# A change to a kernel

A Trainium2 kernel in raw Bass. Each change is traced through the code before it is run; then its result is given, and at the end why.

## The inputs

From the reference program:

~~~python
kernel_name = 'mk_gnn_resnorm_d2_gnn_r32_375d34'
~~~

The reference program's inputs, by name, type and shape:

~~~text
x: float32 [3125, 256]
src: int32 [53125]
dst: int32 [53125]
edge_weight: float32 [53125]
L0_gnn_W_self: float32 [3, 256, 256]
L0_gnn_W_neigh: float32 [3, 256, 256]
L0_gnn_bias: float32 [3, 256]
~~~

## The kernel

This version passes the check below. Parts that the changes do not touch are left out, as marked.

~~~python
from contextlib import ExitStack
import concourse.bass as bass
from concourse import mybir
ALU = mybir.AluOpType
ACT = mybir.ActivationFunctionType
AX = mybir.AxisListType
F32 = mybir.dt.float32
F16 = mybir.dt.float16
I32 = mybir.dt.int32
N = 3125
D = 256
E = 53125
LAYERS = 3
NP = 125
NT = N // NP
G5 = 5
NG = N // G5
GT = NG // NT
WIN = 128
ROWS = E // NP
KT = D // 128
LO = 2048.0
CHUNKS = (8, 8, 9)
BANKS = ((4, 4), (4, 4), (4, 4, 1))
NC_ROW = G5 * len(CHUNKS)
NB_TILE = sum(len(b) for b in BANKS)
NB_ROW = G5 * NB_TILE
GW = 52
EPS = 1e-5
MAGIC = 12582912.0
HI_MAX = 60000.0
SLOTS = 3
def before(v, period, slots):
    if v >= slots:
        return v - slots
    last = (period - 1) - ((period - 1 - v) % slots)
    return last - period
def after(engine, sem, count):
    if isinstance(count, int) and count <= 0:
        return
    engine.wait_ge(sem, count)
class Steps:
    def __init__(self, engine, sem):
        self.engine, self.sem, self.base, self.start, self.k = engine, sem, 0, 0, 0
    def row(self, j, per):
        self.start, self.k = self.base + per * j, 0
    def end_rows(self, per):
        assert self.k == per, (self.k, per)
        self.base += G5 * per
        self.start, self.k = self.base, 0
    def __call__(self, instruction):
        instruction.then_inc(self.sem, 1)
        self.k += 1
        self.engine.wait_ge(self.sem, self.start + self.k)
    def done(self):
        self.base += self.k
        self.start, self.k = self.base, 0
def build(nc, x, pairs, dst, heads, ew, w_self, w_neigh, bias, bias_cols, out, feat_t):
    with ExitStack() as ctx:
        def sb(name, shape, dt):
            return ctx.enter_context(nc.sbuf_tensor(name, shape, dt))
        def ps(name, shape):
            return ctx.enter_context(nc.psum_tensor(name, shape, F32))
        def sem(name):
            return ctx.enter_context(nc.semaphore(name))
        counts_mem = sb("counts", [NP, NT * G5 * NG + 1], F16)
        counts = counts_mem[:, 0:NT * G5 * NG].rearrange("p (a g) -> p a g", g=NG)
        messages = sb("messages", [NP, NT, 2 * D], F16)
        hot_mem = sb("hot", [128, 4 * NP * 9], F16)
        hot = hot_mem[:, :].rearrange("p (r s n) -> p r s n", r=2, s=2)
        early = sb("early", [128, NP * 9 + 2 * NG + 1], F16)
        feat_in = sb("feat_in", [128, SLOTS, D], F32)
        feat_out = sb("feat_out", [128, SLOTS, D], F32)
        wn = sb("wn", [128, KT, D], F32)
        ws = sb("ws", [128, KT, D], F32)
        ident = sb("ident", [128, 128], F32)
        bias_t = sb("bias_t", [128, LAYERS, KT], F32)
        win_w = sb("win_w", [NP, WIN], F32)
        win_s = sb("win_s", [NP, WIN], F32)
        win_j = sb("win_j", [NP, WIN], F32)
        rest = sb("rest", [NP, 2, D], F32)
        degree = sb("degree", [NP, NT], F32)
        inv_deg = sb("inv_deg", [NP, NT], F32)
        square = sb("square", [NP, D], F32)
        squares = sb("squares", [NP, D], F32)
        small = sb("small", [NP, 64], F32)
        ramp9 = early[:, 0:NP * 9].rearrange("p (v n) -> p v n", n=9)
        key_src = early[:, NP * 9:NP * 9 + NG]
        key_dst = early[:, NP * 9 + NG:NP * 9 + 2 * NG]
        late = early[:, :].bitcast(F32)
        w1 = late[:, 0:KT * D].rearrange("p (k n) -> p k n", k=KT)
        bias_row = late[0:NP, KT * D:KT * D + D]
        ramp_d = late[:, 768:768 + D]
        slot_no = late[0:GW, 1024:1024 + WIN]
        tmp, tmp_i = counts_mem[:, :].bitcast(F32), counts_mem[:, :].bitcast(I32)
        def area(base, k, n, view=tmp):
            return view[:, base:base + k * n].rearrange("p (k n) -> p k n", k=k)
        rows_a, rows_b = tmp_i[:, 0:ROWS], tmp_i[:, 512:512 + ROWS]
        heads_i, heads_f = tmp_i[:, 1024:1024 + ROWS], tmp[:, 1536:1536 + ROWS]
# ... lines 100 to 119 left out
        agg = [ps(f"agg{q}", [128, 512]) for q in range(3)]
        own = [ps(f"own{q}", [128, 512]) for q in range(2)]
        turn = [ps(f"turn{q}", [128, 512]) for q in range(2)]
        mix = ps("mix", [128, 512])
# ... lines 124 to 133 left out
        dve_step, keys_ok, keys_turned, act_step = sem("dve_step"), sem("keys_ok"), sem("keys_turned"), sem("act_step")
        keys_kept = sem("keys_kept")
        hot_ok, summed, kept = sem("hot_ok"), sem("summed"), sem("kept")
        xt_kept, feat_read = sem("xt_kept"), sem("feat_read")
        msg_ok, hi_ok, rest_ok, lo_ok = sem("msg_ok"), sem("hi_ok"), sem("rest_ok"), sem("lo_ok")
        range_seen = sem("range_seen")
        agg_ok, h_ok = sem("agg_ok"), sem("h_ok")
        h_turned, ht_kept = sem("h_turned"), sem("ht_kept")
        late_ok, edges_ok, edges_turned, factor_ok, scattered, w1_ok = (
            sem("late_ok"), sem("edges_ok"), sem("edges_turned"), sem("factor_ok"), sem("scattered"), sem("w1_ok"))
        xb_ok, var_ok, root_ok, mixed, out_ok = (
            sem("xb_ok"), sem("var_ok"), sem("root_ok"), sem("mixed"), sem("out_ok"))
        var2_ok, root2_ok, res_ok = sem("var2_ok"), sem("root2_ok"), sem("res_ok")
        x_tiles = x.rearrange("(t p j) f -> t p j f", t=G5, p=NP)
        out_tiles = out.rearrange("(t p j) f -> t p j f", t=G5, p=NP)
        self_w = w_self.rearrange("l (k p) n -> l p k n", p=128)
        neigh_w = w_neigh.rearrange("l (k p) n -> l p k n", p=128)
        def in_slot(q):
            return feat_in[:, q, 0:KT * NP].rearrange("p (k n) -> p k n", k=KT)
        def out_slot(q):
            return feat_out[:, q, 0:KT * NP].rearrange("p (k n) -> p k n", k=KT)
        per_row = [len([b for b in range(G5) if b % SLOTS == q]) for q in range(SLOTS)]
        def nth(n, j, b):
            if b < 0:
                j, b = j - 1, b + G5
            return per_row[b % SLOTS] * (G5 * n + j) + b // SLOTS + 1
        def rows(engine, body):
            body(0)
            with engine.Fori(1, G5) as j:
                body(j)
        block = ctx.enter_context(nc.Block())
        @block.sync
        def _(sp):
            sp.dma_start(heads_i, heads.rearrange("(a r) -> a r", a=1).broadcast_to([NP, ROWS])
                         ).then_inc(heads_in, 16)
            sp.dma_start(bias_t[:, :, :], bias_cols).then_inc(bias_in, 16)
            sp.dma_start(wn[:, :, :], neigh_w[0]).then_inc(wn_in, 16)
            sp.dma_start(ws[:, :, :], self_w[0]).then_inc(ws_in, 16)
            def load_x(j):
                for b in range(G5):
                    after(sp, feat_read, G5 * j + before(b, G5, SLOTS) + 1)
                    sp.dma_start(feat_in[0:NP, b % SLOTS, :], x_tiles[b, :, j, :]
                                 ).then_inc(feat_loaded[b % SLOTS], 16)
            for j in range(G5):
                load_x(j)
            def load_features(layer, n, fresh):
                def load(j):
                    if fresh:
                        for q in range(SLOTS):
                            sp.wait_ge(feat_stored[q], 16 * per_row[q] * (G5 * layer + j + 1))
                    for b in range(G5):
                        sp.wait_ge(feat_read, NT * n + G5 * j + before(b, G5, SLOTS) + 1)
                        sp.dma_start(feat_in[:, b % SLOTS, 0:KT * NP], feat_t[layer, G5 * j + b]
                                     ).then_inc(feat_loaded[b % SLOTS], 16)
                        if n == 5:
                            if j == 0 and b < SLOTS:
                                sp.wait_ge(feat_stored[b], 16 * per_row[b] * G5 * LAYERS)
                            after(sp, h_ok, 2 * NT + G5 * j + before(b, G5, SLOTS) + 1)
                            sp.dma_start(feat_out[0:NP, b % SLOTS, :], x_tiles[b, :, j, :]
                                         ).then_inc(x_loaded[b % SLOTS], 16)
                for j in range(G5):
                    load(j)
            for layer in range(LAYERS):
                if layer:
                    load_features(layer, 2 * layer, True)
                    sp.wait_ge(feat_read, 2 * NT * layer)
                    sp.dma_start(ws[:, :, :], self_w[layer]).then_inc(ws_in, 16)
                load_features(layer, 2 * layer + 1, layer == 0)
                if layer + 1 < LAYERS:
                    sp.wait_ge(feat_read if layer else msg_ok, NT * (2 * layer + 1))
                    sp.dma_start(wn[:, :, :], neigh_w[layer + 1]).then_inc(wn_in, 16)
        @block.gpsimd
        def _(pool):
            nc.gpsimd.memset(ident[:, :], 0.0).then_inc(pool_step, 1)
            nc.gpsimd.iota(thr_i, pattern=[[NG, 5]], base=0, channel_multiplier=G5).then_inc(constants, 1)
# ... lines 209 to 227 left out
            nc.gpsimd.indirect_dma_start(
                out=win_w[:, :], out_offset=None, in_=ew.rearrange("(n a) -> n a", a=1),
                in_offset=bass.IndirectOffsetOnAxis(ap=start_i[:, 0:1], axis=0),
                bounds_check=E, oob_is_err=False).then_inc(win_w_in, 16)
            def see_range(layer):
                def row(j):
                    for b in range(G5):
                        at = 2 * (NT * layer + G5 * j + b)
                        pool.wait_ge(hi_ok, NT * layer + G5 * j + b + 1)
                        pool.wait_ge(range_seen, at + 2)
                        tile = messages[:, G5 * j + b, 0:D]
                        nc.gpsimd.tensor_tensor(square[:, :], tile, tile, ALU.mult).then_inc(range_seen, 1)
                        pool.wait_ge(range_seen, at + 3)
                        nc.gpsimd.tensor_tensor(squares[:, :], squares[:, :], square[:, :], ALU.add
                                                ).then_inc(range_seen, 1)
                rows(pool, row)
            see_range(0)
            pool.wait_ge(hot_ok, NC_ROW * G5)
            nc.gpsimd.iota(slot_no, pattern=[[1, WIN]], base=1, channel_multiplier=0,
                           allow_small_or_imprecise_dtypes=True).then_inc(late_ok, 1)
            nc.gpsimd.iota(ramp_d, pattern=[[1, D]], base=0, channel_multiplier=0,
                           allow_small_or_imprecise_dtypes=True).then_inc(late_ok, 1)
            pool.dma_start(bias_row, bias[LAYERS - 1:LAYERS, :].broadcast_to([NP, D])).then_inc(bias_row_in, 16)
            see_range(1)
            see_range(2)
            pool.wait_ge(bias_row_in, 16)
            def store_out(j, b):
                j, b = (j - 1, b + G5) if b < 0 else (j, b)
                pool.wait_ge(res_ok, G5 * j + b + 1)
                pool.dma_start(out_tiles[b, :, j, :], res_sb[:, b % 2, :]).then_inc(out_stored[b % 2], 16)
            def add_bias(j):
                for b in range(G5):
                    q = b % SLOTS
                    pool.wait_ge(x_loaded[q], 16 * nth(0, j, b))
                    nc.gpsimd.tensor_tensor(feat_out[0:NP, q, :], feat_out[0:NP, q, :], bias_row,
                                            ALU.add).then_inc(xb_ok, 1)
                    if not (isinstance(j, int) and b == 0):
                        store_out(j, b - 1)
            rows(pool, add_bias)
            store_out(G5, -1)
            pool.wait_ge(out_stored[0], 16 * 15)
            pool.wait_ge(out_stored[1], 16 * 10)
        @block.tensor
        def _(pe):
            pe.wait_ge(constants, 3)
            pe.wait_ge(keys_ok, 1)
            for bank, keys in ((own, vc), (turn, vd)):
                for t in range(5):
                    to = bank[t // 4][:, WIN * (t % 4):WIN * (t % 4) + NP]
                    ins = nc.tensor.transpose(to, keys[:, t, :], ident[0:NP, 0:NP])
            ins.then_inc(keys_turned, 1)
            pe.wait_ge(keys_kept, 4)
            def build_row(j):
                for b in range(G5):
                    tile = G5 * j + b
                    def turn_x():
                        pe.wait_ge(feat_loaded[b % SLOTS], 16 * nth(0, j, b))
                        after(pe, xt_kept, G5 * j + before(b, G5, 2) + 1)
                        for k in range(KT):
                            ins = nc.tensor.transpose(turn[b % 2][:, k * NP:(k + 1) * NP],
                                                      feat_in[0:NP, b % SLOTS, k * 128:(k + 1) * 128],
                                                      ident[0:NP, 0:NP])
                        ins.then_inc(feat_read, 1)
                    def message():
                        if b == 0 and isinstance(j, int):
                            pe.wait_ge(wn_in, 16)
                        pe.wait_ge(xt_kept, tile + 1)
                        after(pe, rest_ok, G5 * j + before(b, G5, 2) + 1)
                        for k in range(KT):
                            ins = nc.tensor.matmul(own[b % 2][0:NP, 0:D], out_slot(b % SLOTS)[:, k, :],
                                                   wn[:, k, :], start=(k == 0), stop=(k == KT - 1))
                        ins.then_inc(msg_ok, 1)
                    turn_x()
                    u = b * NB_TILE
# ... lines 302 to 317 left out
            def aggregate(layer):
                n = 2 * layer + 1
                def turn_h(j, b):
                    t = NT * layer + G5 * j + b
                    pe.wait_ge(h_ok, t + 1)
                    after(pe, ht_kept, t)
                    for k in range(KT):
                        ins = nc.tensor.transpose(turn[0][:, k * NP:(k + 1) * NP],
                                                  h_sb[:, b % G5 % 2, k * 128:(k + 1) * 128], ident[0:NP, 0:NP])
                    ins.then_inc(h_turned, 1)
                def mix_h(j, b):
                    t = G5 * j + b
                    pe.wait_ge(ht_kept, 2 * NT + t + 1)
                    after(pe, out_ok, t)
                    for k in range(KT):
                        ins = nc.tensor.matmul(mix[0:NP, 0:D], ut_sb[:, b % G5 % 2, k, :], w1[:, k, :],
                                               start=(k == 0), stop=(k == KT - 1))
                    ins.then_inc(mixed, 1)
                def scatter(groups, first):
                    for q, g in enumerate(groups):
                        pe.wait_ge(factor_ok, first + q + 1)
                        for k, bank in enumerate((mix, turn[1])):
                            ins = nc.tensor.matmul(bank[:, bass.ds(g * 5, 5)], factor[:, q % 2, k * 128:(k + 1) * 128],
                                                   hot_j[:, g, :], start=True, stop=True)
                        ins.then_inc(scattered, 1)
                def row(j):
                    for b in range(G5):
                        tile = NT * layer + G5 * j + b
                        lagged = not (isinstance(j, int) and b == 0)
                        pe.wait_ge(feat_loaded[b % SLOTS], 16 * nth(n, j, b))
                        after(pe, h_ok, NT * layer + G5 * j + before(b, G5, 2) + 1)
                        for k in range(KT):
                            ins = nc.tensor.matmul(own[b % 2][0:NP, 0:D], in_slot(b % SLOTS)[:, k, :],
                                                   ws[:, k, :], start=(k == 0), stop=(k == KT - 1))
                        ins.then_inc(feat_read, 1)
                        after(pe, h_ok, NT * layer + G5 * j + before(b, G5, 3) + 1)
                        for s in range(NT):
                            ins = nc.tensor.matmul(agg[b % 3][0:NP, :], counts[:, G5 * s + j, b * NP:(b + 1) * NP],
                                                   messages[:, s, :], start=(s == 0), stop=(s == NT - 1))
                            if s == 12 and lagged:
                                turn_h(j, b - 1)
                            if s == 20 and layer == 2 and lagged:
                                mix_h(j, b - 1)
                            if s == 16 and layer == 1:
                                t = G5 * j + b
                                scatter((2 * t, 2 * t + 1), 2 * t)
                        ins.then_inc(agg_ok, 1)
                if layer == 0:
                    pe.wait_ge(kept, NB_ROW * G5)
                pe.wait_ge(ws_in, 16 * (layer + 1))
                pe.wait_ge(lo_ok, NT * (layer + 1))
                rows(pe, row)
                turn_h(G5, -1)
                if layer == 1:
                    scatter((GW - 2, GW - 1), GW - 2)
                if layer == 2:
                    mix_h(G5, -1)
            def messages_of(layer):
                n = 2 * layer
                pe.wait_ge(wn_in, 16 * (layer + 1))
                pe.wait_ge(h_ok, NT * layer)
                def row(j):
                    for b in range(G5):
                        pe.wait_ge(feat_loaded[b % SLOTS], 16 * nth(n, j, b))
                        after(pe, rest_ok, NT * layer + G5 * j + before(b, G5, 2) + 1)
                        for k in range(KT):
                            ins = nc.tensor.matmul(own[b % 2][0:NP, 0:D], in_slot(b % SLOTS)[:, k, :],
                                                   wn[:, k, :], start=(k == 0), stop=(k == KT - 1))
                        ins.then_inc(feat_read, 1)
                rows(pe, row)
            aggregate(0)
            pe.wait_ge(edges_ok, 1)
            for q, window in enumerate((win_w, win_s, win_j)):
                ins = nc.tensor.transpose(turn[1][:, q * GW:(q + 1) * GW], window[0:GW, :], ident[0:GW, 0:GW])
            ins.then_inc(edges_turned, 1)
            messages_of(1)
            aggregate(1)
            messages_of(2)
            pe.wait_ge(w1_ok, 2)
            aggregate(2)
        @block.scalar
        def _(act):
            act.dma_start(rows_a, dst[0:E].rearrange("(p n) -> p n", n=ROWS)).then_inc(rows_in, 16)
            act.dma_start(rows_b, dst[1:E + 1].rearrange("(p n) -> p n", n=ROWS)).then_inc(rows_in, 16)
            act.wait_ge(keys_turned, 1)
            for bank, keys in ((own, key_src), (turn, key_dst)):
                nc.scalar.activation(keys[:, 0:4 * NP].rearrange("p (t g) -> p t g", t=4),
                                     bank[0][:, :].rearrange("p (t g) -> p t g", g=WIN)[:, :, 0:NP],
                                     ACT.Copy).then_inc(keys_kept, 1)
                nc.scalar.activation(keys[:, 4 * NP:NG], bank[1][:, 0:NP], ACT.Copy).then_inc(keys_kept, 1)
            def build_row(j):
                for b in range(G5):
                    tile = G5 * j + b
                    q = b % SLOTS
                    act.wait_ge(feat_read, tile + 1)
                    after(act, feat_stored[q], 16 * (nth(0, j, b) - 1))
                    after(act, msg_ok, G5 * j + before(b, G5, SLOTS) + 1)
                    nc.scalar.activation(feat_out[:, q, 0:KT * NP], turn[b % 2][:, 0:KT * NP],
                                         ACT.Copy).then_inc(xt_kept, 1)
                    u = b * NB_TILE
                    g = b * GT
                    for c in range(len(CHUNKS)):
                        for m in BANKS[c]:
                            act.wait_ge(summed, NB_ROW * j + u + 1)
                            nc.scalar.activation(counts[:, :, bass.ds(j * NP + g, m)],
                                                 built[u % 4][0:NP, 0:m * NP].rearrange("p (m k) -> p k m", m=m),
                                                 ACT.Copy).then_inc(kept, 1)
                            u += 1
                            g += m
                        if c == 0:
                            act.wait_ge(xt_kept, tile + 1)
                            act.dma_start(feat_t[0, tile], feat_out[:, q, 0:KT * NP]).then_inc(feat_stored[q], 16)
                            act.wait_ge(msg_ok, tile + 1)
                            nc.scalar.activation(messages[:, tile, 0:D], own[b % 2][0:NP, 0:D],
                                                 ACT.Copy).then_inc(hi_ok, 1)
            act.wait_ge(win_w_in, 16)
            rows(act, build_row)
            act.wait_ge(bias_in, 16)
            def keep_h(layer):
                def row(j):
                    for b in range(G5):
                        q, t = b % SLOTS, NT * layer + G5 * j + b
                        act.wait_ge(h_turned, t + 1)
                        act.wait_ge(feat_stored[q], 16 * (nth(layer + 1, j, b) - 1))
                        for k in range(KT):
                            ins = nc.scalar.activation(out_slot(q)[:, k, :], turn[0][:, k * NP:(k + 1) * NP], ACT.Relu,
                                                       bias=bias_t[:, layer, k:k + 1])
                        ins.then_inc(ht_kept, 1)
                        act.wait_ge(ht_kept, t + 1)
                        act.dma_start(feat_t[layer + 1, G5 * j + b], feat_out[:, q, 0:KT * NP]
                                      ).then_inc(feat_stored[q], 16)
                rows(act, row)
            def keep_hi(layer):
                act.wait_ge(agg_ok, NT * layer)
                act.wait_ge(range_seen, 2 * NT * layer + 2)
                def row(j):
                    for b in range(G5):
                        act.wait_ge(feat_read, 2 * NT * layer + G5 * j + b + 1)
                        nc.scalar.activation(messages[:, G5 * j + b, 0:D], own[b % 2][0:NP, 0:D],
                                             ACT.Copy).then_inc(hi_ok, 1)
                rows(act, row)
            keep_h(0)
            act.wait_ge(edges_turned, 1)
            nc.scalar.activation(turned, turn[1][:, 0:3 * GW].rearrange("p (q g) -> p q g", q=3),
                                 ACT.Copy).then_inc(act_step, 1)
            keep_hi(1)
            keep_h(1)
            act.wait_ge(scattered, GW)
            for k, bank in enumerate((mix, turn[1])):
                nc.scalar.activation(w1[:, k, :], bank[:, 0:D], ACT.Copy).then_inc(w1_ok, 1)
            keep_hi(2)
            def finish_ut(j, b):
                j, b = (j - 1, b + G5) if b < 0 else (j, b)
                t = G5 * j + b
                act.wait_ge(h_turned, 2 * NT + t + 1)
                after(act, mixed, G5 * j + before(b, G5, 2) + 1)
                nc.scalar.activation(ut_sb[:, b % 2, :, :],
                                     turn[0][:, 0:KT * NP].rearrange("p (k n) -> p k n", k=KT),
                                     ACT.Copy).then_inc(ht_kept, 1)
                act.wait_ge(var2_ok, t + 1)
                nc.scalar.activation(small[:, 20:21], small[:, 19:20], ACT.Sqrt, bias=small[:, 40:41]
                                     ).then_inc(root2_ok, 1)
            def row(j):
                for b in range(G5):
                    if not (isinstance(j, int) and b == 0):
                        finish_ut(j, b - 1)
                    act.wait_ge(var_ok, G5 * j + b + 1)
                    nc.scalar.activation(small[:, 8:9], small[:, 7:8], ACT.Sqrt, bias=small[:, 40:41]
                                         ).then_inc(root_ok, 1)
            rows(act, row)
            finish_ut(G5, -1)
        @block.vector
        def _(dve):
            step = Steps(dve, dve_step)
            v = nc.vector
            dve.wait_ge(constants, 3)
            step(v.tensor_copy(thr, thr_i))
            step(v.memset(small[:, 40:41], EPS))
            dve.wait_ge(heads_in, 16)
            step(v.tensor_copy(heads_f, heads_i))
            for t in range(5):
                step(v.tensor_scalar(junk, heads_f, thr[:, t:t + 1], 0.0, ALU.is_lt, ALU.add,
                                     accum_out=cnt[:, t:t + 1]))
            step(v.tensor_scalar(head_row, cnt, 1.0, 0.0, ALU.subtract, ALU.max))
            v.tensor_copy(row_i, head_row).then_inc(rows_at, 1)
            dve.wait_ge(rows_in, 32)
            step(v.tensor_tensor(junk, rows_a, rows_b, ALU.is_gt))
            step(v.tensor_reduce(small[:, 41:42], junk, AX.X, ALU.max))
            dve.wait_ge(found_in, 80)
            step(v.tensor_copy(found_f, found_i))
            for t in range(5):
# ... lines 509 to 512 left out
            v.tensor_copy(start_i, head_row).then_inc(windows_at, 1)
            dve.wait_ge(win_in, 80)
            step(v.tensor_copy(f_src, win[:, :, :, 1]))
            step(v.tensor_copy(f_dst, win[:, :, :, 0]))
# ... lines 517 to 546 left out
            def split(layer, tile, b):
                dve.wait_ge(hi_ok, NT * layer + tile + 1)
                after(dve, lo_ok, NT * layer + tile - b + before(b, G5, 2) + 1)
                v.tensor_tensor(rest[:, b % 2, :], own[b % 2][0:NP, 0:D], messages[:, tile, 0:D],
                                ALU.subtract).then_inc(rest_ok, 1)
                dve.wait_ge(rest_ok, NT * layer + tile + 1)
                v.tensor_scalar(messages[:, tile, D:2 * D], rest[:, b % 2, :], LO, None, ALU.mult).then_inc(lo_ok, 1)
# ... lines 554 to 571 left out
            def make_h(layer, j, b):
                t = NT * layer + G5 * j + b
                dve.wait_ge(agg_ok, t + 1)
                step(v.tensor_scalar(agg_sb[:, b % 2, :], agg[b % 3][0:NP, D:2 * D], 1.0 / LO, None, ALU.mult))
                step(v.tensor_tensor(agg_sb[:, b % 2, :], agg_sb[:, b % 2, :], agg[b % 3][0:NP, 0:D], ALU.add))
                after(dve, h_turned, NT * layer + G5 * j + before(b, G5, 2) + 1)
                return v.scalar_tensor_tensor(out=h_sb[:, b % 2, :], in0=agg_sb[:, b % 2, :],
                                              scalar=inv_deg[:, bass.ds(G5 * j + b, 1)], in1=own[b % 2][0:NP, 0:D],
                                              op0=ALU.mult, op1=ALU.add)
            def split_rows(layer):
                dve.wait_ge(agg_ok, NT * layer)
                def row(j):
                    for b in range(G5):
                        split(layer, G5 * j + b, b)
                rows(dve, row)
# ... lines 587 to 593 left out
            def last_use(i, n):
                mine = win_k[:, bass.ds(i, n)].unsqueeze(2).broadcast_to([GW, n, WIN])
                theirs = win_k.unsqueeze(1).broadcast_to([GW, n, WIN])
                step(v.tensor_tensor(same[:, 0:n, :], mine, theirs, ALU.is_equal))
                step(v.tensor_tensor(same[:, 0:n, :], same[:, 0:n, :],
                                     slot_no.unsqueeze(1).broadcast_to([GW, n, WIN]), ALU.mult))
                step(v.tensor_reduce(last[:, bass.ds(i, n)], same[:, 0:n, :], AX.X, ALU.max))
            def row0(j):
                step.row(j, 5 * G5)
                for b in range(G5):
                    make_h(0, j, b).then_inc(h_ok, 1)
                    last_use((G5 * j + b) * 5, 5)
# ... lines 606 to 610 left out
            step(v.scalar_tensor_tensor(out=last, in0=win_k, scalar=5.0 * D + 0.5, in1=last,
                                        op0=ALU.is_lt, op1=ALU.mult))
            dve.wait_ge(win_w_in, 16)
            v.tensor_tensor(win_w[0:GW, :], win_w[0:GW, :], last, ALU.mult).then_inc(edges_ok, 1)
            split_rows(1)
            dve.wait_ge(act_step, 1)
            for j in range(5):
                ins = v.tensor_scalar(hot_j[:, :, j], turned[:, 2, :], float(j), None, ALU.is_equal)
            step(ins)
            step.done()
            def make_factor(g, q):
                after(dve, scattered, g - 1)
                v.tensor_scalar(factor[:, q, :], ramp_d, turned[:, 1, bass.ds(g, 1)], turned[:, 0, bass.ds(g, 1)],
                                ALU.is_equal, ALU.mult).then_inc(factor_ok, 1)
            def row1(j):
                step.row(j, 2 * G5)
                for b in range(G5):
                    for q in range(2):
                        make_factor(2 * (G5 * j + b) + q, q)
                    make_h(1, j, b).then_inc(h_ok, 1)
            rows(dve, row1)
            step.end_rows(2 * G5)
            for q in range(2):
                make_factor(GW - 2 + q, q)
            split_rows(2)
            def norm(value, at, t, var, root):
                step(v.bn_stats(small[:, at:at + 6], value))
                v.memset(small[:, 60:61], 0.0)
                v.bn_aggr(small[:, at + 6:at + 8], small[:, at:at + 6]).then_inc(var, 1)
                dve.wait_ge(root, t + 1)
                step(v.reciprocal(small[:, at + 9:at + 10], small[:, at + 8:at + 9]))
            def nth2(j, b):
                return (3, 2)[b % 2] * j + b // 2 + 1
            def finish(j, b):
                j, b = (j - 1, b + G5) if b < 0 else (j, b)
                t = G5 * j + b
                r = res_sb[:, b % 2, :]
                dve.wait_ge(mixed, t + 1)
                after(dve, out_stored[b % 2], 16 * (nth2(j, b) - 1))
                v.tensor_tensor(r, h_sb[:, b % 2, :], mix[0:NP, 0:D], ALU.add).then_inc(out_ok, 1)
                dve.wait_ge(out_ok, t + 1)
                norm(r, 12, t, var2_ok, root2_ok)
                v.tensor_scalar(r, r, small[:, 18:19], small[:, 21:22], ALU.subtract, ALU.mult).then_inc(res_ok, 1)
            def row2(j):
                step.row(j, 8 * G5)
                if not isinstance(j, int):
                    step.start = step.start - 2
                for b in range(G5):
# ... lines 659 to 661 left out
                    step(make_h(2, j, b))
                    z = h_sb[:, b % 2, :]
                    dve.wait_ge(xb_ok, t + 1)
                    step(v.tensor_tensor(z, z, feat_out[0:NP, b % SLOTS, :], ALU.add))
                    norm(z, 0, t, var_ok, root_ok)
                    v.tensor_scalar(z, z, small[:, 6:7], small[:, 9:10], ALU.subtract, ALU.mult).then_inc(h_ok, 1)
            row2(0)
            with dve.Fori(1, G5) as j:
                row2(j)
            step.base, step.k = step.base + 5 * 8 * G5 - 2, 0
            step.start = step.base
            finish(G5, -1)
_OUT = (N, D)
def kernel(x, src, dst, edge_weight, L0_gnn_W_self, L0_gnn_W_neigh, L0_gnn_bias):
    import numpy as np
    import concourse.bacc as bacc
    from concourse.bass_utils import run_bass_kernel_spmd as run
    src, dst, ew = np.asarray(src), np.asarray(dst), np.asarray(edge_weight)
    dst_pad = np.concatenate([dst, np.full(WIN, N, dst.dtype)])
    src_pad = np.concatenate([src, np.zeros(WIN, src.dtype)])
    arrays = {
        "x": np.asarray(x),
        "pairs": np.ascontiguousarray(np.stack([dst_pad, src_pad], 1)),
        "dst": dst_pad,
        "heads": np.ascontiguousarray(dst[::NP]),
        "ew": np.concatenate([ew, np.zeros(WIN, ew.dtype)]),
        "w_self": np.asarray(L0_gnn_W_self),
        "w_neigh": np.asarray(L0_gnn_W_neigh),
        "bias": np.asarray(L0_gnn_bias),
        "bias_cols": np.ascontiguousarray(np.asarray(L0_gnn_bias).reshape(LAYERS, KT, 128).transpose(2, 0, 1)),
    }
    nc = bacc.Bacc("TRN2", target_bir_lowering=False, num_devices=1)
    args = [nc.dram_tensor(k, v.shape, mybir.dt.from_np(v.dtype), kind="ExternalInput").ap()
            for k, v in arrays.items()]
    out = nc.dram_tensor("out", _OUT, F32, kind="ExternalOutput").ap()
    feat_t = nc.dram_tensor("feat_t", (LAYERS, NT, 128, KT * NP), F32, kind="Internal").ap()
    build(nc, *args, out, feat_t)
    return run(nc, [arrays], core_ids=[0]).results[0]["out"]
~~~

## The check

Each version is built for the chip and then run in the instruction-level simulator with its race detector on. The run must end, and the outputs must be finite and agree with the reference within bounds. A version can fail by a data race, a semaphore race, a deadlock, NaN or inf, wrong values, a read of memory that it has not written, or a refusal by the build. The simulator fills memory that was never written with NaN and refuses most reads of bytes that still belong to an earlier tile.

## Change 1, to the kernel above

~~~diff
--- before.py
+++ after.py
@@ -55,7 +55,7 @@
     def done(self):
         self.base += self.k
         self.start, self.k = self.base, 0
-def build(nc, x, pairs, dst, heads, ew, w_self, w_neigh, bias, bias_cols, out, feat_t):
+def build(nc, x, pairs, dst, heads, ew, w_self, w_neigh, bias, bias_cols, out, feat_t, g_feat, g_matrix):
     with ExitStack() as ctx:
         def sb(name, shape, dt):
             return ctx.enter_context(nc.sbuf_tensor(name, shape, dt))
@@ -78,12 +78,14 @@
         win_w = sb("win_w", [NP, WIN], F32)
         win_s = sb("win_s", [NP, WIN], F32)
         win_j = sb("win_j", [NP, WIN], F32)
-        rest = sb("rest", [NP, 2, D], F32)
+        rest_t = sb("rest", [128, 2 * D], F32)
+        rest = rest_t[0:NP, :].rearrange("p (r f) -> p r f", r=2)
         degree = sb("degree", [NP, NT], F32)
         inv_deg = sb("inv_deg", [NP, NT], F32)
         square = sb("square", [NP, D], F32)
         squares = sb("squares", [NP, D], F32)
         small = sb("small", [NP, 64], F32)
+        general = sb("general", [1, 1], I32)
         ramp9 = early[:, 0:NP * 9].rearrange("p (v n) -> p v n", n=9)
         key_src = early[:, NP * 9:NP * 9 + NG]
         key_dst = early[:, NP * 9 + NG:NP * 9 + 2 * NG]
@@ -143,6 +145,8 @@
             sem("late_ok"), sem("edges_ok"), sem("edges_turned"), sem("factor_ok"), sem("scattered"), sem("w1_ok"))
         xb_ok, var_ok, root_ok, mixed, out_ok = (
             sem("xb_ok"), sem("var_ok"), sem("root_ok"), sem("mixed"), sem("out_ok"))
+        checks_ok, checked, general_ok, special_done = (
+            sem("checks_ok"), sem("checked"), sem("general_ok"), sem("special_done"))
         var2_ok, root2_ok, res_ok = sem("var2_ok"), sem("root2_ok"), sem("res_ok")
         x_tiles = x.rearrange("(t p j) f -> t p j f", t=G5, p=NP)
         out_tiles = out.rearrange("(t p j) f -> t p j f", t=G5, p=NP)
@@ -161,6 +165,32 @@
             body(0)
             with engine.Fori(1, G5) as j:
                 body(j)
+        def gen(base, n, view=tmp):
+            return view[:, base:base + n]
+        g_ramp, g_hot = gen(0, N), gen(3200, N)
+        g_sum = area(6400, NT, D + 1)
+        g_rows = gen(12900, D + 1)
+        g_later, g_keys, g_same = gen(13200, NP), gen(13400, NP), gen(13600, NP)
+        g_h, g_mean, g_x, g_st = gen(13800, D), gen(14100, D), gen(14400, D), gen(14700, D)
+        g_bias = gen(15000, LAYERS * D)
+        g_zero = gen(15800, 512)
+        g_t = rest_t[:, 0:4 * NP].rearrange("p (q n) -> p q n", q=4)
+        g_c = gen(16400, 32)
+        g_pair, g_idx, g_part = gen(16500, 2, tmp_i), gen(16504, 1, tmp_i), gen(16506, 1, tmp_i)
+        g_w = gen(16508, 1)
+        g_hot_rows, g_step2 = sem("general_rows"), sem("general_place")
+        g_carried = sem("general_carried")
+        g_names = ("const", "step", "in", "pair", "got", "hot", "sum", "add", "key", "keys_t", "idx", "scat", "zeroed",
+                   "tile", "mean", "tr", "kept", "prod", "var", "root", "unit", "st", "stored", "w", "cleared")
+        (g_const, g_step, g_in, g_pair_in, g_got, g_hot_ok, g_summed, g_added, g_key_ok, g_keys_t, g_idx_ok, g_scat,
+         g_zeroed, g_tile_in, g_mean_ok, g_turned, g_kept, g_prod, g_var, g_root, g_unit, g_st_ok, g_stored, g_w_in,
+         g_cleared) = (sem("general_" + n) for n in g_names)
+        def if_general(engine, body):
+            engine.wait_ge(general_ok, 1)
+            flag = engine.value_load(general[0:1, 0:1], min_val=0, max_val=1)
+            with engine.If(flag > 0):
+                engine.wait_ge(special_done, 1)
+                body()
         block = ctx.enter_context(nc.Block())
         @block.sync
         def _(sp):
@@ -267,6 +297,35 @@
             store_out(G5, -1)
             pool.wait_ge(out_stored[0], 16 * 15)
             pool.wait_ge(out_stored[1], 16 * 10)
+            nc.gpsimd.memset(square[:, :], 0.0).then_inc(special_done, 1)
+            def general_path():
+                nc.gpsimd.iota(g_ramp, pattern=[[1, N]], base=0, channel_multiplier=0,
+                               allow_small_or_imprecise_dtypes=True).then_inc(g_const, 1)
+                nc.gpsimd.iota(g_part, pattern=[[0, 1]], base=0, channel_multiplier=1).then_inc(g_const, 1)
+                nc.gpsimd.memset(g_zero, 0.0).then_inc(g_zeroed, 1)
+                pool.wait_ge(g_zeroed, 1)
+                nc.gpsimd.memset(g_rows[:, D:D + 1], 1.0).then_inc(g_const, 1)
+                nc.gpsimd.memset(g_c[:, 31:32], 0.0).then_inc(g_carried, 1)
+                with pool.Fori(0, ROWS) as r:
+                    pool.wait_ge(g_w_in, r * 16 + 16)
+                    pool.wait_ge(g_idx_ok, r + 1)
+                    pool.wait_ge(g_carried, r + 1)
+                    nc.gpsimd.tensor_tensor(g_c[:, 31:32], g_zero[:, 0:1], g_zero[:, 0:1], ALU.add
+                                            ).then_inc(g_carried, 1)
+                    nc.gpsimd.indirect_dma_start(
+                        out=g_matrix, out_offset=bass.IndirectOffsetOnAxis(ap=g_idx[:, 0:1], axis=0),
+                        in_=g_w, in_offset=None, bounds_check=D * D - 1, oob_is_err=False).then_inc(g_scat, 16)
+                for layer in range(LAYERS):
+                    with pool.Fori(0, ROWS) as r:
+                        pool.wait_ge(g_got, r + (layer * ROWS + 1))
+                        pool.wait_ge(g_carried, r + ((layer + 1) * ROWS + 1))
+                        nc.gpsimd.tensor_tensor(g_c[:, 31:32], g_zero[:, 0:1], g_zero[:, 0:1], ALU.add
+                                                ).then_inc(g_carried, 1)
+                        nc.gpsimd.indirect_dma_start(
+                            out=g_rows[:, 0:D], out_offset=None, in_=x if layer == 0 else g_feat[layer - 1],
+                            in_offset=bass.IndirectOffsetOnAxis(ap=g_idx[:, 0:1], axis=0),
+                            bounds_check=N - 1, oob_is_err=False).then_inc(g_hot_rows, 16)
+            if_general(pool, general_path)
         @block.tensor
         def _(pe):
             pe.wait_ge(constants, 3)
@@ -394,7 +453,53 @@
             aggregate(1)
             messages_of(2)
             pe.wait_ge(w1_ok, 2)
+            pe.wait_ge(checks_ok, 1)
+            nc.tensor.matmul(turn[1][0:1, 0:2], small[:, 45:46], small[:, 43:45], start=True, stop=True
+                             ).then_inc(checked, 1)
             aggregate(2)
+            def general_path():
+                pe.wait_ge(g_const, 3)
+                with pe.Fori(0, ROWS) as r:
+                    pe.wait_ge(g_key_ok, r + 1)
+                    nc.tensor.transpose(turn[0][0:NP, 0:NP], g_keys, ident[0:NP, 0:NP]).then_inc(g_keys_t, 1)
+                pe.wait_ge(g_in, 32)
+                banks = agg + own + turn + [mix]
+                for layer in range(LAYERS):
+                    with pe.Fori(0, ROWS) as r:
+                        pe.wait_ge(g_hot_rows, r * 16 + 16 * (layer * ROWS + 1))
+                        pe.wait_ge(g_hot_ok, r + (layer * ROWS + 1))
+                        for t in range(NT):
+                            if t >= len(banks):
+                                pe.wait_ge(g_added, r * NT + (layer * ROWS * NT + t - len(banks) + 1))
+                            nc.tensor.matmul(banks[t % len(banks)][0:NP, 0:D + 1], g_hot[:, t * NP:(t + 1) * NP],
+                                             g_rows, start=True, stop=True).then_inc(g_summed, 1)
+                    pe.wait_ge(g_in, 32 + 32 * (layer + 1))
+                    with pe.Fori(0, NT) as t:
+                        at = t + (NT * layer + 1)
+                        pe.wait_ge(g_tile_in, at * 32)
+                        pe.wait_ge(g_mean_ok, at)
+                        for q, side in enumerate((g_h, g_mean)):
+                            for k in range(KT):
+                                ins = nc.tensor.transpose(agg[0][:, (2 * q + k) * NP:(2 * q + k + 1) * NP],
+                                                          side[:, k * 128:(k + 1) * 128], ident[0:NP, 0:NP])
+                        ins.then_inc(g_turned, 1)
+                        pe.wait_ge(g_kept, at if layer < 2 else t * 2 + (2 * NT + 1))
+                        for q in range(4):
+                            ins = nc.tensor.matmul(own[0][0:NP, 0:D], g_t[:, q, :], (ws, wn)[q // 2][:, q % 2, :],
+                                                   start=(q == 0), stop=(q == 3))
+                        ins.then_inc(g_prod, 1)
+                        if layer == 2:
+                            pe.wait_ge(g_unit, t + 1)
+                            for k in range(KT):
+                                ins = nc.tensor.transpose(agg[0][:, k * NP:(k + 1) * NP],
+                                                          g_mean[:, k * 128:(k + 1) * 128], ident[0:NP, 0:NP])
+                            ins.then_inc(g_turned, 1)
+                            pe.wait_ge(g_kept, t * 2 + (2 * NT + 2))
+                            for k in range(KT):
+                                ins = nc.tensor.matmul(own[1][0:NP, 0:D], g_t[:, k, :], w1[:, k, :],
+                                                       start=(k == 0), stop=(k == 1))
+                            ins.then_inc(g_prod, 1)
+            if_general(pe, general_path)
         @block.scalar
         def _(act):
             act.dma_start(rows_a, dst[0:E].rearrange("(p n) -> p n", n=ROWS)).then_inc(rows_in, 16)
@@ -486,6 +591,45 @@
                                          ).then_inc(root_ok, 1)
             rows(act, row)
             finish_ut(G5, -1)
+            def general_path():
+                act.dma_start(g_bias, bias.rearrange("(a l) d -> a (l d)", a=1).broadcast_to([NP, LAYERS * D])
+                              ).then_inc(g_in, 16)
+                act.wait_ge(g_zeroed, 1)
+                for half in range(2):
+                    act.dma_start(g_matrix.rearrange("(p n) a -> p (n a)", n=1024)[:, half * 512:half * 512 + 512],
+                                  g_zero[0:64, :]).then_inc(g_cleared, 16)
+                act.wait_ge(g_cleared, 32)
+                with act.Fori(0, ROWS) as r:
+                    act.dma_start(g_pair, pairs[bass.ds(r * NP, NP), :]).then_inc(g_pair_in, 16)
+                    act.dma_start(g_w, ew[bass.ds(r * NP, NP)].rearrange("(p a) -> p a", a=1)).then_inc(g_w_in, 16)
+                    act.wait_ge(g_scat, r * 16 + 16)
+                act.dma_start(w1, g_matrix.rearrange("(k p n) a -> p k (n a)", k=KT, p=128)).then_inc(g_in, 16)
+                for layer in range(LAYERS):
+                    with act.Fori(0, ROWS) as r:
+                        act.dma_start(g_pair, pairs[bass.ds(r * NP, NP), :]).then_inc(g_pair_in, 16)
+                        act.wait_ge(g_added, (r + (layer * ROWS + 1)) * NT)
+                    act.dma_start(wn[:, :, :], neigh_w[layer]).then_inc(g_in, 16)
+                    act.dma_start(ws[:, :, :], self_w[layer]).then_inc(g_in, 16)
+                    feat = x if layer == 0 else g_feat[layer - 1]
+                    to = out if layer == LAYERS - 1 else g_feat[layer]
+                    with act.Fori(0, NT) as t:
+                        act.dma_start(g_h, feat[bass.ds(t * NP, NP), :]).then_inc(g_tile_in, 16)
+                        act.dma_start(g_x, x[bass.ds(t * NP, NP), :]).then_inc(g_tile_in, 16)
+                        for q in range(2 if layer == 2 else 1):
+                            act.wait_ge(g_turned, t + (NT * layer + 1) if layer < 2 else t * 2 + (2 * NT + 1 + q))
+                            n = 4 if q == 0 else 2
+                            nc.scalar.activation(g_t[:, 0:n, :],
+                                                 agg[0][:, 0:n * NP].rearrange("p (q n) -> p q n", q=n),
+                                                 ACT.Copy).then_inc(g_kept, 1)
+                            if layer == 2:
+                                act.wait_ge(g_var, t * 2 + (1 + q))
+                                nc.scalar.activation(g_c[:, 8:9], g_c[:, 7:8], ACT.Sqrt, bias=small[:, 40:41]
+                                                     ).then_inc(g_root, 1)
+                        act.wait_ge(g_st_ok, t + (NT * layer + 1))
+                        act.dma_start(to[bass.ds(t * NP, NP), :], g_st).then_inc(g_stored, 16)
+                        act.wait_ge(g_stored, t * 16 + 16 * (NT * layer + 1))
+                act.wait_ge(g_stored, 16 * NT * LAYERS)
+            if_general(act, general_path)
         @block.vector
         def _(dve):
             step = Steps(dve, dve_step)
@@ -633,6 +777,19 @@
             for q in range(2):
                 make_factor(GW - 2 + q, q)
             split_rows(2)
+            dve.wait_ge(range_seen, 2 * NT * LAYERS + 2)
+            step(v.tensor_reduce(small[:, 42:43], squares[:, :], AX.X, ALU.add))
+            step(v.tensor_scalar(small[:, 42:43], small[:, 42:43], HI_MAX * HI_MAX, None, ALU.is_lt))
+            step(v.scalar_tensor_tensor(out=small[:, 43:44], in0=small[:, 41:42], scalar=1.0,
+                                        in1=small[:, 42:43], op0=ALU.add, op1=ALU.subtract))
+            step(v.tensor_reduce(small[:, 44:45], degree[:, :], AX.X, ALU.add))
+            v.memset(small[:, 45:46], 1.0).then_inc(checks_ok, 1)
+            dve.wait_ge(checked, 1)
+            step(v.tensor_scalar(small[0:1, 46:47], turn[1][0:1, 1:2], float(E), None, ALU.not_equal))
+            step(v.tensor_scalar(small[0:1, 47:48], turn[1][0:1, 0:1], 0.0, None, ALU.is_gt))
+            step(v.tensor_tensor(small[0:1, 46:47], small[0:1, 46:47], small[0:1, 47:48], ALU.max))
+            v.tensor_copy(general[0:1, 0:1], small[0:1, 46:47]).then_inc(general_ok, 1)
+            step.done()
             def norm(value, at, t, var, root):
                 step(v.bn_stats(small[:, at:at + 6], value))
                 v.memset(small[:, 60:61], 0.0)
@@ -671,6 +828,86 @@
             step.base, step.k = step.base + 5 * 8 * G5 - 2, 0
             step.start = step.base
             finish(G5, -1)
+            def general_path():
+                dve.wait_ge(g_const, 3)
+                one = Steps(dve, g_step)
+                one(v.tensor_copy(g_c[:, 0:1], g_part))
+                one(v.tensor_scalar(g_later, g_ramp[:, 0:NP], g_c[:, 0:1], None, ALU.is_gt))
+                one.done()
+                per = 7
+                with dve.Fori(0, ROWS) as r:
+                    one.row(r, per)
+                    dve.wait_ge(g_pair_in, r * 16 + 16)
+                    one(v.tensor_copy(g_c[:, 1:3], g_pair))
+                    one(v.tensor_scalar(g_c[:, 3:5], g_c[:, 1:3], float(D), None, ALU.is_lt))
+                    one(v.tensor_tensor(g_c[:, 3:4], g_c[:, 3:4], g_c[:, 4:5], ALU.mult))
+                    one(v.scalar_tensor_tensor(out=g_c[:, 5:6], in0=g_c[:, 2:3], scalar=float(D), in1=g_c[:, 1:2],
+                                               op0=ALU.mult, op1=ALU.add))
+                    one(v.scalar_tensor_tensor(out=g_c[:, 5:6], in0=g_c[:, 5:6], scalar=-float(D * D),
+                                               in1=g_c[:, 3:4], op0=ALU.add, op1=ALU.mult))
+                    v.tensor_scalar(g_keys, g_zero[:, 0:NP], g_c[:, 5:6], None, ALU.add).then_inc(g_key_ok, 1)
+                    dve.wait_ge(g_keys_t, r + 1)
+                    one(v.scalar_tensor_tensor(out=g_same, in0=turn[0][0:NP, 0:NP], scalar=g_c[:, 5:6], in1=g_later,
+                                               op0=ALU.is_equal, op1=ALU.mult))
+                    one(v.tensor_reduce(g_c[:, 6:7], g_same, AX.X, ALU.max))
+                    v.scalar_tensor_tensor(out=g_c[:, 10:11], in0=g_c[:, 6:7], scalar=float(D * D), in1=g_c[:, 5:6],
+                                           op0=ALU.mult, op1=ALU.add).then_inc(g_step2, 1)
+                    dve.wait_ge(g_step2, r + 1)
+                    v.tensor_scalar(g_idx, g_c[:, 10:11], float(D * D), None, ALU.add).then_inc(g_idx_ok, 1)
+                assert one.k == per
+                one.base += ROWS * per
+                one.start, one.k = one.base, 0
+                dve.wait_ge(g_in, 32)
+                def general_norm(value, t, q):
+                    one(v.bn_stats(g_c[:, 12:18], value))
+                    v.memset(g_c[:, 30:31], 0.0)
+                    v.bn_aggr(g_c[:, 6:8], g_c[:, 12:18]).then_inc(g_var, 1)
+                    dve.wait_ge(g_root, t * 2 + (1 + q))
+                    one(v.reciprocal(g_c[:, 9:10], g_c[:, 8:9]))
+                for layer in range(LAYERS):
+                    one(v.memset(g_sum, 0.0))
+                    one.done()
+                    with dve.Fori(0, ROWS) as r:
+                        one.row(r, 1)
+                        dve.wait_ge(g_pair_in, r * 16 + 16 * ((layer + 1) * ROWS + 1))
+                        v.tensor_copy(g_idx, g_pair[:, 1:2]).then_inc(g_got, 1)
+                        one(v.tensor_copy(g_c[:, 1:2], g_pair[:, 0:1]))
+                        v.tensor_scalar(g_hot, g_ramp, g_c[:, 1:2], None, ALU.is_equal).then_inc(g_hot_ok, 1)
+                        banks = agg + own + turn + [mix]
+                        for t in range(NT):
+                            dve.wait_ge(g_summed, r * NT + (layer * ROWS * NT + t + 1))
+                            v.tensor_tensor(g_sum[:, t, :], g_sum[:, t, :], banks[t % len(banks)][0:NP, 0:D + 1],
+                                            ALU.add).then_inc(g_added, 1)
+                    one.base += ROWS
+                    one.start, one.k = one.base, 0
+                    dve.wait_ge(g_added, (layer + 1) * ROWS * NT)
+                    per = 3 if layer < 2 else 9
+                    with dve.Fori(0, NT) as t:
+                        one.row(t, per)
+                        at = t + (NT * layer + 1)
+                        degrees = g_sum[:, t, D:D + 1]
+                        one(v.tensor_scalar(g_c[:, 2:3], degrees, 1.0, None, ALU.max))
+                        one(v.reciprocal(g_c[:, 3:4], g_c[:, 2:3]))
+                        v.tensor_scalar(g_mean, g_sum[:, t, 0:D], g_c[:, 3:4], None, ALU.mult).then_inc(g_mean_ok, 1)
+                        dve.wait_ge(g_prod, at if layer < 2 else t * 2 + (2 * NT + 1))
+                        one(v.tensor_tensor(g_st, own[0][0:NP, 0:D], g_bias[:, layer * D:(layer + 1) * D], ALU.add))
+                        if layer < 2:
+                            v.tensor_scalar(g_st, g_st, 0.0, None, ALU.max).then_inc(g_st_ok, 1)
+                        else:
+                            dve.wait_ge(g_tile_in, at * 32)
+                            one(v.tensor_tensor(g_st, g_st, g_x, ALU.add))
+                            general_norm(g_st, t, 0)
+                            v.tensor_scalar(g_mean, g_st, g_c[:, 6:7], g_c[:, 9:10], ALU.subtract, ALU.mult
+                                            ).then_inc(g_unit, 1)
+                            dve.wait_ge(g_prod, t * 2 + (2 * NT + 2))
+                            one(v.tensor_tensor(g_st, g_mean, own[1][0:NP, 0:D], ALU.add))
+                            general_norm(g_st, t, 1)
+                            v.tensor_scalar(g_st, g_st, g_c[:, 6:7], g_c[:, 9:10], ALU.subtract, ALU.mult
+                                            ).then_inc(g_st_ok, 1)
+                    assert one.k == per, (one.k, per)
+                    one.base += NT * per
+                    one.start, one.k = one.base, 0
+            if_general(dve, general_path)
 _OUT = (N, D)
 def kernel(x, src, dst, edge_weight, L0_gnn_W_self, L0_gnn_W_neigh, L0_gnn_bias):
     import numpy as np
@@ -695,5 +932,7 @@
             for k, v in arrays.items()]
     out = nc.dram_tensor("out", _OUT, F32, kind="ExternalOutput").ap()
     feat_t = nc.dram_tensor("feat_t", (LAYERS, NT, 128, KT * NP), F32, kind="Internal").ap()
-    build(nc, *args, out, feat_t)
+    g_feat = [nc.dram_tensor(f"g_feat{q}", (N, D), F32, kind="Internal").ap() for q in range(LAYERS - 1)]
+    g_matrix = nc.dram_tensor("g_matrix", (D * D, 1), F32, kind="Internal").ap()
+    build(nc, *args, out, feat_t, g_feat, g_matrix)
     return run(nc, [arrays], core_ids=[0]).results[0]["out"]
~~~

### Trace

1. Hunks in order.
- `build` gains `g_feat`, `g_matrix`.
- `rest` becomes a view of `rest_t` [128, 512] F32; `general` [1, 1] I32 is added.
- Four semaphores `checks_ok`, `checked`, `general_ok`, `special_done`.
- `gen` views over `counts_mem`, 28 `general_*` semaphores, `if_general`.
- Pool: a memset of `square`, then a conditional path.
- PE: a matmul into `turn[1][0:1, 0:2]` before `aggregate(2)`, then a conditional path.
- Act: a conditional path at the end.
- DVE: a check block after `split_rows(2)` using `small` columns 42 to 47, then a conditional path at the end.
- `kernel`: internal DRAM tensors `g_feat0/1` and `g_matrix`.

2. Space. Bytes per partition of the printed tensors: counts 156252, messages 25600, hot 9000, early 4752, feat_in and feat_out 6144, wn and ws 4096, ident 512, bias_t 24, three windows 1536, rest 2048, degree and inv_deg 200, square and squares 2048, small 256. The sum is 212468. The Trainium skill gives about 208 KiB usable, 212992. `rest_t` has the same 2048 bytes, so only `general` is added: 4 bytes, giving 212472. Rounding each tensor up to 32 gives about 212608. Lines 100 to 119 are left out, so another allocation there cannot be excluded, but the growth is one word or one rounded slot. PSUM stays at 3+2+2+1 = 8 banks.

3. Does `rest` still work? `split` uses `rest[:, b % 2, :]`; the view is [125, 2, 256] over the same bytes. `g_t` takes 500 of 512 columns on 128 partitions. This closes.

4. Does the DVE check block read written data, in order? `dve.wait_ge(range_seen, 2 * NT * LAYERS + 2)` is 152. In `see_range`, the last tile has layer 2, j=4, b=4: `at` = 2*74 = 148, the waits are on 150 and 151, and the last add raises the count to 152. Only at 152 is `squares` complete. The initial 2 come from left-out lines, but `range_seen, at + 2` at tile 0 already depends on them. `small[:, 41:42]` comes from the early `tensor_reduce(..., junk, ...)`, followed by a step wait. `degree` is written in left-out lines; its use there cannot be seen, but its name and `inv_deg` indicate a full [125, 25] count.

5. Can this DVE wait form a cycle? Pool's `see_range(2)` needs `hi_ok` up to 75, from `keep_hi(2)` on act. That needs `feat_read` from `messages_of(2)` on PE and `range_seen` 102, which is reached after `see_range(1)`. `messages_of(2)` needs `rest_ok` from `split_rows(2)`, which precedes the new wait. None of these needs `checks_ok`. PE waits for `checks_ok` only after `messages_of(2)` and `w1_ok`. DVE raises it and then waits for `checked`, which PE's next matmul raises. No cycle. Pool reaches `add_bias` only after `see_range(2)`, and DVE's `xb_ok` wait is later still.

6. The chain through `small`. Columns 42, 43 and 44 are each a `step(...)`, which waits for its own completion. `v.memset(small[:, 45:46], 1.0).then_inc(checks_ok, 1)` follows. PE reads 43:45 and 45 after `checks_ok` 1, so all four columns are covered. Act touches columns 8, 19, 20 and 40; `norm` uses 0 to 9, 12 to 21 and 60. The printed uses do not overlap 42 to 47.

7. The matmul: lhsT [125, 1], rhs [125, 2], output [1, 2] F32 in one bank, `start=True`. Legal. Is `turn[1]` free? Its last writer was `scatter` in layer 1, and its last reader the act copy to `w1[:, 1, :]`. `pe.wait_ge(w1_ok, 2)` stands before the matmul. After it, `aggregate(2)` uses `own`, `agg`, `turn[0]` and, through `mix_h`, `mix`. `scatter` runs only where `layer == 1`. The DVE reads of `turn[1][0:1, ...]` after `checked` therefore meet no PE write and no act read. The bank collision the Trainium skill warns of does not arise.

8. What value does the flag take? Column 43 is (unsorted + 1) - in_range: 1 - 1 = 0 per partition for sorted `dst` and squares below 3.6e9. Column 44 sums over partitions to 53125, an exact fp32 integer. Then `not_equal` gives 0, `is_gt` 0, max 0, and the copy writes int 0 to `general`. The passing special path builds on heads of sorted `dst`, so the check's inputs should give 0. If a message range tripped it, the general path would run in full. `v.tensor_copy(general...)` follows a step wait and carries `general_ok`.

9. Step accounting. `end_rows(2 * G5)` leaves k = 0. The block makes 4 + 3 = 7 steps; `step.done()` adds 7 to base. `row2` starts at `base + 40*j`, and its correction of 2 is relative to that start. The final `base + 5*8*G5 - 2` is relative too. Consistent.

10. Pool's `memset(square)`: does it race with Pool's last read of `square`? No Pool wait for 152 is printed. But Pool waits `res_ok` in `store_out`, DVE raises `res_ok` only after its own wait on 152, and so the last read is complete. Closed through DVE.

11. `if_general`: each of the four engines waits `general_ok` 1 and loads `general[0:1, 0:1]`, written before that increment. With flag 0 the body is skipped, so `special_done` remaining 1 hurts nobody. No engine writes `general` afterwards.

12. The body is still built. Views: `g_sum` ends at 6400 + 6425 = 12825, below 12900; `g_rows` ends at 13157; `g_bias` at 15768; `g_zero` at 16312; the last at 16509, all inside 39063 words. Matmul outputs are 257 columns, inside 512; transposes fill 500 columns. Pool touches SBUF only; its DMAs are indirect ones. `g_matrix` as `(p n)` with n=1024 gives 64 rows, matching `g_zero[0:64, :]`. Counts reach 31875 for `g_added`. New names do not collide. Semaphores grow by 32, with about 33 printed others and those left out.

13. Step asserts: the pair loop has 5 + 2 = 7, equal to `per`. The tile loop has 3 below layer 2; in layer 2 it has 3 + 1 + 2 + 1 + 2 = 9. Both asserts hold.

14. If the branch were taken, does the scatter loop advance? Trip 0: act loads pair and weight; DVE makes `g_key_ok` 1; PE turns it; DVE raises `g_idx_ok` 1; Pool scatters after `g_w_in` 16 and `g_carried` 1; act waits `g_scat` 16. Pool's `g_const` increments total 3, as PE and DVE wait. The last trip, r = 424, waits `g_scat` 6800. No stall. In the gather loop, act refills `g_pair` only after `g_added` 25*(r+1), which follows DVE's use.

15. Weighing: no certain fault was found. The riskiest new access is the check matmul into `turn[1]` with its DVE read, closed by `pe.wait_ge(w1_ok, 2)` and `dve.wait_ge(checked, 1)`. The remaining risk is in the large body as built, in the flag if `degree` is altered in unseen lines, and in tight SBUF. The forecast is a pass.

Verdict before the run: it passes the check (chance of passing: 80 in 100).

### Result

The version passed the check.

## Why change 1 passed

A near version failed with a data race:

~~~text
RaceCondition: Single-core race (core 0)
READ(hot) without proper synchronization with prior op WRITE(hot) which is DVE instruction #674, but this READ is only synchronized with DVE instructions through #672.
Prior Instruction I-8875 : DVE TensorScalarPtr wait:S[agg_ok]>=51 out=[dt.float32@hot_set:[[2250, 125], [1, 256]]] in=[dt.float32@agg0_set+256:[[512, 125], [1, 256]], 0.00048828125] op0=AluOpType.mult reverse0=False op1=AluOpType.bypass reverse1=False apply_transpose=False is_tensor_scalar_addr=False is_scalar_tensor_tensor=False is_tensor_tensor_scan=False negate_second_output=False  update:S[dve_step]++1
[cut]
~~~

From that version to this one (the hunks that bear on the fault; 3 others are left out):

~~~diff
--- before.py
+++ after.py
@@ -784,4 +790,5 @@
             step(v.tensor_tensor(small[0:1, 46:47], small[0:1, 46:47], small[0:1, 47:48], ALU.max))
             v.tensor_copy(general[0:1, 0:1], small[0:1, 46:47]).then_inc(general_ok, 1)
+            step.done()
             def norm(value, at, t, var, root):
                 step(v.bn_stats(small[:, at:at + 6], value))
~~~

The easiest break was the step count that every later `step(...)` wait of the special path uses. The check block makes seven `step(...)` calls after `step.end_rows(2 * G5)`. `step.done()` adds those seven to `base` before `step.row(j, 8 * G5)` in `row2` sets `start` from it.

Without that call, `row2` resets `k` while `base` stays seven short. The first waits in `make_h(2, ...)` ask for counts of `dve_step` already reached, so the DVE does not wait for its own writes.

In the hunk shown, the near version lacks only that line; three other hunks are not printed. Its message names the writer, DVE instruction #674, with `agg_ok` at 51, input `agg0` offset 256, factor 0.00048828125 and an update of `dve_step`: the first `tensor_scalar` of `make_h` in layer 2, tile 0. The unsynchronised reader of `hot`, not named, is likely the following `tensor_tensor` on `agg_sb`.

The rule comes from the message: a read must be synchronised with the prior write, here only through #672. The Trainium skill also says the DRAIN does not make a same-engine read-after-write safe, so the near version would likely be at risk on a chip (not run).

The waits and increments of `g_carried` lie in the conditional body and are not tied to this message.

The trace in hindsight. The forecast was right. Step 9 decided it: seven steps, `step.done()` adds 7, and `row2` starts from the corrected `base`. Recounted, 4 + 3 = 7 holds.

One false statement: step 6, "Act touches columns 8, 19, 20 and 40", omits column 7, read by `nc.scalar.activation(small[:, 8:9], small[:, 7:8], ...)`; 42 to 47 remain disjoint from it.

Steps 2, 4 and 8 leaned on left-out lines: the remaining allocations, the first two `range_seen` increments and the writes of `degree`. The pass settles the space and build doubts. It does not show which value the flag took, so the conditional bodies' execution stays unshown (not run).

To carry over. When a block of counted steps is inserted between two phases that take their wait values from a running base, count the new increments and check that the base is advanced by that number before the next phase sets its start.
